# Rebalanced attention schedule: key evacuation split into half-steps, earlier transposes, and a new ACT/DVE division of the transpose copies

A Trainium2 kernel in raw Bass, reviewed for correctness before it was run.

## The reference

~~~python
import numpy as np
import jax
import jax.numpy as jnp
def _softmax(x, axis=-1):
    return jax.nn.softmax(x, axis=axis)
def _gelu(x):
    return jax.nn.gelu(x, approximate=True)
def _silu(x):
    return jax.nn.silu(x)
def _sigmoid(x):
    return jax.nn.sigmoid(x)
def _layernorm(x, axis=-1, eps=1e-05):
    m = jnp.mean(x, axis=axis, keepdims=True)
    v = jnp.var(x, axis=axis, keepdims=True)
    return (x - m) / jnp.sqrt(v + eps)
def _scatter_add(tgt, idx, src, axis=0):
    return tgt.at[idx].add(src)
def _segment_sum(src, seg, n):
    return jax.ops.segment_sum(src, seg, n)
kernel_name = 'mk_rec_standalone_d1_rec_r8_6bdfae'
def setup_inputs(seed: int=0):
    np.random.seed(seed)
    _w = jnp.asarray
    def _rec_inputs():
        import jax
        import jax.numpy as jnp
        _rk = jax.random.key(seed)
        r_M = -0.00340659 + 1.00146 * jax.random.normal(jax.random.fold_in(_rk, 1), (512, 512), jnp.float32)
        r_mask = jax.random.bernoulli(jax.random.fold_in(_rk, 2), 0.8999, (1, 512, 6250))
        return (r_M, r_mask)
    r_M, r_mask = _rec_inputs()
    def _L0_rec_setup():
        import jax, jax.numpy as jnp
        import numpy as np
        HEADS = 8
        DIM_HEADS = 64
        LN_EPS = 1e-05
        def layer_norm(x):
            mu = jnp.mean(x, axis=-1, keepdims=True)
            var = jnp.var(x, axis=-1, keepdims=True)
            return (x - mu) / jnp.sqrt(var + LN_EPS)
        key = jax.random.key(seed)
        ks = jax.random.split(key, 12)
        e, n, M_dim, d = (256, 6250, 512, 256)
        inner = HEADS * DIM_HEADS
        s = lambda fan: 1.0 / np.sqrt(fan)
        return {'M': jax.random.normal(ks[0], (e, M_dim), jnp.float32), 'x': jax.random.normal(ks[1], (n, d), jnp.float32), 'mask': jax.random.bernoulli(ks[2], 0.9, (1, e, n)), 'Wq': jax.random.normal(ks[3], (inner, M_dim), jnp.float32) * s(M_dim), 'Wkv': jax.random.normal(ks[4], (2 * inner, d), jnp.float32) * s(d), 'bkv': jax.random.normal(ks[5], (2 * inner,), jnp.float32) * 0.01, 'Wo': jax.random.normal(ks[6], (M_dim, inner), jnp.float32) * s(inner), 'bo': jax.random.normal(ks[7], (M_dim,), jnp.float32) * 0.01, 'W1': jax.random.normal(ks[8], (4 * M_dim, M_dim), jnp.float32) * s(M_dim), 'b1': jax.random.normal(ks[9], (4 * M_dim,), jnp.float32) * 0.01, 'W2': jax.random.normal(ks[10], (M_dim, 4 * M_dim), jnp.float32) * s(4 * M_dim), 'b2': jax.random.normal(ks[11], (M_dim,), jnp.float32) * 0.01}
    _L0_rec_all = _L0_rec_setup()
    _L0_rec_in = {k: v for k, v in _L0_rec_all.items() if k in ('x', 'Wq', 'Wkv', 'bkv', 'Wo', 'bo', 'W1', 'b1', 'W2', 'b2')}
    del _L0_rec_all
    return {'r_M': r_M, 'r_mask': r_mask, 'L0_rec_x': _L0_rec_in['x'], 'L0_rec_Wq': _L0_rec_in['Wq'], 'L0_rec_Wkv': _L0_rec_in['Wkv'], 'L0_rec_bkv': _L0_rec_in['bkv'], 'L0_rec_Wo': _L0_rec_in['Wo'], 'L0_rec_bo': _L0_rec_in['bo'], 'L0_rec_W1': _L0_rec_in['W1'], 'L0_rec_b1': _L0_rec_in['b1'], 'L0_rec_W2': _L0_rec_in['W2'], 'L0_rec_b2': _L0_rec_in['b2']}
def reference(r_M, r_mask, L0_rec_x, L0_rec_Wq, L0_rec_Wkv, L0_rec_bkv, L0_rec_Wo, L0_rec_bo, L0_rec_W1, L0_rec_b1, L0_rec_W2, L0_rec_b2):
    import jax
    import jax.numpy as jnp
    def _L0_rec_ref(M, x, mask, Wq, Wkv, bkv, Wo, bo, W1, b1, W2, b2):
        import jax, jax.numpy as jnp
        import numpy as np
        HEADS = 8
        DIM_HEADS = 64
        LN_EPS = 1e-05
        def layer_norm(x):
            mu = jnp.mean(x, axis=-1, keepdims=True)
            var = jnp.var(x, axis=-1, keepdims=True)
            return (x - mu) / jnp.sqrt(var + LN_EPS)
        e, M_dim = M.shape
        h, dh = (HEADS, DIM_HEADS)
        q = (M @ Wq.T).reshape(e, h, dh).transpose(1, 0, 2)
        kv = x @ Wkv.T + bkv
        k, v = jnp.split(kv, 2, axis=-1)
        n = x.shape[0]
        k = k.reshape(n, h, dh).transpose(1, 0, 2)
        v = v.reshape(n, h, dh).transpose(1, 0, 2)
        sim = jnp.einsum('hid,hjd->hij', q, k) * dh ** (-0.5)
        sim = jnp.where(mask, sim, -1000000000.0)
        attn = jax.nn.softmax(sim, axis=-1)
        out = jnp.einsum('hij,hjd->hid', attn, v)
        out = out.transpose(1, 0, 2).reshape(e, h * dh)
        out = out @ Wo.T + bo
        m = layer_norm(out + M)
        ffn = jax.nn.relu(m @ W1.T + b1) @ W2.T + b2
        z = layer_norm(ffn + m)
        return z
    y = _L0_rec_ref(r_M, L0_rec_x, r_mask, L0_rec_Wq, L0_rec_Wkv, L0_rec_bkv, L0_rec_Wo, L0_rec_bo, L0_rec_W1, L0_rec_b1, L0_rec_W2, L0_rec_b2)
    return y
_drawn_inputs = setup_inputs
def setup_inputs(seed=0):
    import zlib
    import numpy as np
    out = dict(_drawn_inputs(seed))
    spreads = {}
    factors = {'L0_rec_bkv': 5.271, 'L0_rec_bo': 5.614, 'L0_rec_b1': 8.0, 'L0_rec_b2': 6.723}
    for name, (base, spread) in spreads.items():
        noise = np.random.default_rng([zlib.crc32(name.encode()), seed]).standard_normal(out[name].shape)
        drawn = base * np.exp(spread * noise) if base else spread * noise
        out[name] = jnp.asarray(drawn.astype(out[name].dtype))
    for name, factor in factors.items():
        out[name] = (out[name] * factor).astype(out[name].dtype)
    return out
~~~

## The kernel before

This version passed the check below.

~~~python
from contextlib import ExitStack
import concourse.bass as bass
from concourse import mybir
from concourse.alu_op_type import AluOpType as ALU
ACT = mybir.ActivationFunctionType
F32 = mybir.dt.float32
F32R = mybir.dt.float32r
BF16 = mybir.dt.bfloat16
U8 = mybir.dt.uint8
P = 128
E = 512
N = 6250
D = 256
DM = 512
INNER = 512
HEADS = 8
DH = 64
FF = 2048
QT = E // P
PAIRS = HEADS // 2
U = 2 * QT
KT = 7
CHUNK = KT * P
CHUNKS = -(-N // CHUNK)
NPAD = CHUNKS * CHUNK
HALF = CHUNK // 2
TV = 2 * KT
FT = FF // P
DC = D // P
MC = DM // P
KEYS_AT = 3
BIG = 2.0 ** 100
EPS = 1e-5
HALVES = [(half, to) for half in range(2) for to in range(2)]
SCALE = DH ** -0.5
TERMS = ((0, 0), (0, 1), (1, 0))
Q_SLOTS = PAIRS
V_SLOTS = -(-KT // 2)
PRE = Q_SLOTS + 2
TP_USES = (TV + 1) // 3
BODY = PAIRS * U + V_SLOTS + PAIRS
def chunk_schedule(first, last):
    out = []
    def products(p, start, keys):
        done, keys = start, list(keys)
        out.extend([("T", p, 0), ("T", p, 1)])
        if p + 1 < PAIRS:
            out.append(("E", p + 1, start - 1))
        for k in range(KT):
            if k + 1 < KT:
                out.extend([("T", p, 2 * k + 2), ("T", p, 2 * k + 3)])
            out.extend([("W", p, 2 * k), ("W", p, 2 * k + 1)])
            if k == 1:
                out.append(("Z", p, 0))
            if p + 1 < PAIRS and done < U:
                for _ in range(2):
                    if done < U:
                        out.extend([("S", p + 1, done)])
                        if done > start:
                            out.append(("E", p + 1, done - 1))
                        done += 1
                if done == U:
                    out.append(("E", p + 1, U - 1))
            elif keys and k >= KEYS_AT:
                out.append(("K", keys.pop(0), 0))
    def output(p):
        return [] if first and p < 0 else [("F", p, 0), ("A", p, 0)]
    for p in range(PAIRS):
        keys = (2, 3) if p == 0 else () if p == 1 or last else (PAIRS + p - 2,)
        copy = [] if first and p <= 1 else [("C", p - 2, 0)]
        if p == 1:
            out.extend([("V", 0, 0), *copy, ("S", 1, 0), ("V", 0, 1), *output(-1), ("S", 1, 1), ("E", 1, 0),
                        ("V", 0, 2), ("S", 1, 2), ("E", 1, 1), ("V", 0, 3)])
            if not last:
                out.append(("X", 0, 0))
            start = 3
        else:
            out.extend([("S", p, 0), *copy, ("S", p, 1), ("E", p, 0), *output(p - 2)])
            start = 2
        if first and p == 0:
            for i in range(start, U):
                out.extend([("E", p, i - 1), ("S", p, i)])
            out.extend([("E", p, U - 1)] + [("K", k, 0) for k in keys])
        else:
            products(p - 1, start, keys)
    if last:
        tail = PAIRS - 1
        out.extend([("C", tail - 1, 0), *output(tail - 1)])
        products(tail, U, ())
        out.extend([("C", tail, 0), *output(tail)])
    return out
def build(nc, x, mask, mt, mn, wq, wk, wv, bk, bv, wo, bo, w1, b1, w2, b2, out):
    with ExitStack() as ctx:
        def sb(name, shape, dt, where=ctx):
            return where.enter_context(nc.sbuf_tensor(name, shape, dt))
        def psum(name, shape):
            return ctx.enter_context(nc.psum_tensor(name, shape, F32))
        def sem(name):
            return ctx.enter_context(nc.semaphore(name))
        slot = psum("slot", [P, 2, 2, 512])
        tp = psum("tp", [P, 3, 512])
        outT = psum("outT", [P, 512])
        ident = sb("ident", [P, P], F32)
        q2 = [sb("q2_hi", [P, HEADS, E], F32R), sb("q2_lo", [P, HEADS, E], F32R)]
        acc = sb("acc", [P, PAIRS, QT, P], F32)
        bk_sb = sb("bk_sb", [P, PAIRS], F32)
        bv_sb = sb("bv_sb", [P, PAIRS], F32)
        b1_sb = sb("b1_sb", [P, FT], F32)
        bo_sb = sb("bo_sb", [P, DM], F32)
        b2_sb = sb("b2_sb", [P, DM], F32)
        negmax_old = sb("negmax_old", [P, PAIRS, U], F32)
        negmax = sb("negmax", [P, PAIRS, U], F32)
        drop = sb("drop", [P, PAIRS, U], F32)
        alpha = sb("alpha", [P, PAIRS, U], F32)
        psumrow = sb("psumrow", [P, PAIRS, U], F32)
        total = sb("total", [P, PAIRS, U], F32)
        inv = sb("inv", [P, PAIRS, U], F32)
        att = ctx.enter_context(ExitStack())
        wk2 = [sb("wk_hi", [P, DC, INNER], F32R, att), sb("wk_lo", [P, DC, INNER], F32R, att)]
        wv2 = [sb("wv_hi", [P, DC, INNER], F32R, att), sb("wv_lo", [P, DC, INNER], F32R, att)]
        x_raw = sb("x_raw", [P, DC, CHUNK], F32, att)
        x2 = [sb("x_hi", [P, DC, CHUNK], F32R, att), sb("x_lo", [P, DC, CHUNK], F32R, att)]
        kst = sb("kst", [P, HEADS, CHUNK], F32R, att)
        val = sb("val", [P, KT, INNER], F32, att)
        mask_raw = sb("mask_raw", [P, QT, CHUNK], U8, att)
        lower = sb("lower", [P, QT, CHUNK], BF16, att)
        pT = sb("pT", [P, 4, E], F32, att)
        outT_sb = sb("outT_sb", [P, E], F32, att)
        pro = att.enter_context(ExitStack())
        prob = sb("prob", [P, 2, U, CHUNK], F32, pro)
        pro.close()
        pre = att.enter_context(ExitStack())
        mt_raw = sb("mt_raw", [P, MC, E], F32, pre)
        wq_raw = sb("wq_raw", [P, MC, INNER], F32, pre)
        mt2 = [sb("mt_hi", [P, MC, E], F32R, pre), sb("mt_lo", [P, MC, E], F32R, pre)]
        wq2 = [sb("wq_hi", [P, MC, INNER], F32R, pre), sb("wq_lo", [P, MC, INNER], F32R, pre)]
        wk_raw = sb("wk_raw", [P, DC, INNER], F32, pre)
        wv_raw = sb("wv_raw", [P, DC, INNER], F32, pre)
        pre.close()
        att.close()
        ao2 = [sb("ao_hi", [P, PAIRS, E], F32R), sb("ao_lo", [P, PAIRS, E], F32R)]
        wo_raw = sb("wo_raw", [P, PAIRS, DM], F32)
        wo2 = [sb("wo_hi", [P, PAIRS, DM], F32R), sb("wo_lo", [P, PAIRS, DM], F32R)]
        m_res = sb("m_res", [P, QT, DM], F32)
        norm = sb("norm", [P, QT, DM], F32)
        stats = sb("stats", [P, QT, 6], F32)
        meanvar = sb("meanvar", [P, QT, 2], F32)
        var_eps = sb("var_eps", [P, QT], F32)
        minus_half = sb("minus_half", [P, 1], F32)
        rstd = sb("rstd", [P, QT], F32)
        mT2 = [sb("mT_hi", [P, MC, E], F32R), sb("mT_lo", [P, MC, E], F32R)]
        w1_raw = sb("w1_raw", [P, 2, MC, P], F32)
        w12 = [sb("w1_hi", [P, 2, MC, P], F32R), sb("w1_lo", [P, 2, MC, P], F32R)]
        w2_raw = sb("w2_raw", [P, 2, DM], F32)
        w22 = [sb("w2_hi", [P, 2, DM], F32R), sb("w2_lo", [P, 2, DM], F32R)]
        hid = sb("hid", [P, 2, E], F32)
        hid2 = [sb("hid_hi", [P, 2, E], F32R), sb("hid_lo", [P, 2, E], F32R)]
        mt_in, wq_in, wk_in, wv_in = sem("mt_in"), sem("wq_in"), sem("wk_in"), sem("wv_in")
        x_in, mask_in, bias_in = sem("x_in"), sem("mask_in"), sem("bias_in")
        wo_in, mres_in = sem("wo_in"), sem("mres_in")
        w1_in, w2_in = [sem("w1_in0"), sem("w1_in1")], [sem("w2_in0"), sem("w2_in1")]
        out_done = sem("out_done")
        zeroed, ident_ready = sem("zeroed"), sem("ident_ready")
        mt_hi, wq_hi, wk_hi, wv_hi = sem("mt_hi_s"), sem("wq_hi_s"), sem("wk_hi_s"), sem("wv_hi_s")
        mt_lo, wq_lo, wk_lo, wv_lo = sem("mt_lo_s"), sem("wq_lo_s"), sem("wk_lo_s"), sem("wv_lo_s")
        xhi_ready, xlo_ready = sem("xhi_ready"), sem("xlo_ready")
        filled = [sem("filled0"), sem("filled1")]
        drained = [sem("drained0"), sem("drained1")]
        qhi_done, khi_done = sem("qhi_done"), sem("khi_done")
        lower_ready = sem("lower_ready")
        exp_done = sem("exp_done")
        tp_filled = [sem(f"tp_filled{b}") for b in range(3)]
        tp_copied = [sem(f"tp_copied{b}") for b in range(3)]
        pv_done = sem("pv_done")
        outT_copied = sem("outT_copied")
        acc_scaled = sem("acc_scaled")
        drop_ready, alpha_ready = sem("drop_ready"), sem("alpha_ready")
        total_scaled, stats_kept = sem("total_scaled"), sem("stats_kept")
        inv_ready, norm_ready = sem("inv_ready"), sem("norm_ready")
        aoT_filled, aohi, aolo = sem("aoT_filled"), sem("aohi_s"), sem("aolo_s")
        wohi, wolo, mres_ready = sem("wohi_s"), sem("wolo_s"), sem("mres_ready")
        proj_done, m_ready, ln_step, mres2 = sem("proj_done"), sem("m_ready"), sem("ln_step"), sem("mres2")
        mT_filled, mThi, mTlo = sem("mT_filled"), sem("mThi_s"), sem("mTlo_s")
        w1hi, w1lo, w2hi, w2lo = sem("w1hi_s"), sem("w1lo_s"), sem("w2hi_s"), sem("w2lo_s")
        hid_filled, hidhi, hid_f32, hidlo = sem("hid_filled"), sem("hidhi_s"), sem("hid_f32"), sem("hidlo_s")
        half_ready, var_kept = sem("half_ready"), sem("var_kept")
        var_ready, rstd_ready = sem("var_ready"), sem("rstd_ready")
        down_done, z_ready = sem("down_done"), sem("z_ready")
        def in_register(eng, value):
            return value if isinstance(value, int) else eng.to_reg(value)
        def rows(half):
            return slice(DH * half, DH * half + DH)
        def slot_use(c, i):
            g = PRE + i
            return g % 2, c * (BODY // 2) + g // 2
        def slot_plan(sched):
            plan, i = {}, 0
            for step in sched:
                if step[0] in "SVK":
                    plan[step] = i
                    i += 1
            return plan
        def pair_no(c, p):
            return c * PAIRS + p
        def tp_use(n, i):
            return i % 3, n * TP_USES + i // 3
        def chunks(eng, body):
            body(0, chunk_schedule(True, False))
            mid = chunk_schedule(False, False)
            with eng.Fori(1, CHUNKS - 1) as c:
                body(c, mid)
            body(CHUNKS - 1, chunk_schedule(False, True))
        def hidden_tiles(eng, body):
            for j in range(2):
                body(0, j)
            with eng.Fori(2, FT - 3, 2) as i:
                for j in range(2):
                    body(i, j)
            for j in range(2):
                body(FT - 2, j)
        def per_head(stat, p):
            v = stat[:, p, :].rearrange("p (h t) -> p t h", h=2)
            return v.unsqueeze(3).to_broadcast([P, QT, 2, DH])
        def head(p, h):
            start = P * (p % PAIRS) + DH * h
            return slice(start, start + DH)
        def by_head(t):
            return t.rearrange("p t (h d) -> p t h d", h=2)
        block = ctx.enter_context(nc.Block())
        @block.sync
        def _(sp):
            sp.dma_start(mt_raw[:], mt).then_inc(mt_in, 16)
            sp.dma_start(wq_raw[:], wq).then_inc(wq_in, 16)
            sp.dma_start(wk_raw[:], wk).then_inc(wk_in, 16)
            sp.dma_start(x_raw[:], x[0]).then_inc(x_in, 16)
            sp.dma_start(mask_raw[:], mask[0]).then_inc(mask_in, 16)
            sp.dma_start(bk_sb[:], bk).then_inc(bias_in, 16)
            sp.dma_start(wv_raw[:], wv).then_inc(wv_in, 16)
            sp.dma_start(bv_sb[:], bv).then_inc(bias_in, 16)
            sp.dma_start(b1_sb[:], b1).then_inc(bias_in, 16)
            sp.dma_start(bo_sb[:], bo.to_broadcast([P, DM])).then_inc(bias_in, 16)
            sp.dma_start(b2_sb[:], b2.to_broadcast([P, DM])).then_inc(bias_in, 16)
            with sp.Fori(1, CHUNKS) as c:
                sp.wait_ge(mt_in, 16)
                sp.wait_ge(xhi_ready, c)
                sp.wait_ge(xlo_ready, c)
                sp.wait_ge(lower_ready, c * QT)
                sp.dma_start(x_raw[:], x[bass.ds(c, 1)].rearrange("a p k n -> (a p) k n")).then_inc(x_in, 16)
                sp.dma_start(mask_raw[:], mask[bass.ds(c, 1)].rearrange("a p k n -> (a p) k n")).then_inc(mask_in, 16)
            sp.wait_ge(stats_kept, 2 * CHUNKS * PAIRS)
            sp.wait_ge(tp_copied[2], CHUNKS * PAIRS * TP_USES)
            sp.dma_start(wo_raw[:], wo).then_inc(wo_in, 16)
            sp.dma_start(m_res[:], mn).then_inc(mres_in, 16)
            for j in range(2):
                sp.dma_start(w1_raw[:, j], w1[j]).then_inc(w1_in[j], 16)
                sp.dma_start(w2_raw[:, j], w2[j]).then_inc(w2_in[j], 16)
            with sp.Fori(2, FT - 1, 2) as i:
                for j in range(2):
                    for taken in (w1hi, w1lo, w2hi, w2lo):
                        sp.wait_ge(taken, i - 1 + j)
                    sp.dma_start(w1_raw[:, j], w1[bass.ds(i + j, 1)].rearrange("a p k n -> (a p) k n")).then_inc(w1_in[j], 16)
                    sp.dma_start(w2_raw[:, j], w2[bass.ds(i + j, 1)].rearrange("a p n -> (a p) n")).then_inc(w2_in[j], 16)
            for t in range(QT):
                sp.wait_ge(z_ready, t + 1)
                sp.dma_start(out[t], norm[:, t]).then_inc(out_done, 16)
            sp.wait_ge(out_done, 16 * QT)
        @block.gpsimd
        def _(pool):
            nc.gpsimd.memset(ident[:], 0.0).then_inc(zeroed, 1)
            nc.gpsimd.memset(total[:], 0.0)
            nc.gpsimd.memset(acc[:], 0.0)
            nc.gpsimd.memset(negmax_old[:], 3e38).then_inc(zeroed, 1)
            pool.wait_ge(zeroed, 2)
            nc.gpsimd.affine_select(out=ident[:], in_=ident[:], compare_op=ALU.not_equal, fill=1.0, base=0,
                                    pattern=[[-1, P]], channel_multiplier=1).then_inc(ident_ready, 1)
            def lower_tile(t):
                nc.gpsimd.tensor_scalar(lower[:, t], mask_raw[:, t], -1.0, -BIG, ALU.add, ALU.mult).then_inc(lower_ready, 1)
            pool.wait_ge(x_in, 16)
            pool.wait_ge(xhi_ready, 1)
            nc.gpsimd.tensor_tensor(x2[1][:], x_raw[:], x2[0][:], ALU.subtract).then_inc(xlo_ready, 1)
            pool.wait_ge(mask_in, 16)
            for t in range(QT):
                lower_tile(t)
            pool.wait_ge(wv_hi, 1)
            nc.gpsimd.tensor_tensor(wv2[1][:], wv_raw[:], wv2[0][:], ALU.subtract).then_inc(wv_lo, 1)
            def body(c, sched):
                plan = slot_plan(sched)
                if isinstance(c, int) and c == CHUNKS - 1:
                    pool.wait_ge(lower_ready, CHUNKS * QT)
                    nc.gpsimd.memset(lower[:, :, N - c * CHUNK:], 2 * BIG).then_inc(lower_ready, 1)
                for step in sched:
                    kind, p, i = step
                    if kind == "Z":
                        n, p = pair_no(c, p), p % PAIRS
                        pool.wait_ge(exp_done, n * U + U)
                        nc.gpsimd.tensor_tensor(drop[:, p], negmax[:, p], negmax_old[:, p], ALU.subtract).then_inc(drop_ready, 1)
                        read = in_register(pool, n + 1)
                        pool.wait_ge(zeroed, 2)
                        pool.wait_ge(drop_ready, read)
                        nc.gpsimd.tensor_copy(negmax_old[:, p], negmax[:, p]).then_inc(stats_kept, 1)
                        pool.wait_ge(alpha_ready, n + 1)
                        nc.gpsimd.tensor_tensor(total[:, p], total[:, p], alpha[:, p], ALU.mult).then_inc(total_scaled, 1)
                        pool.wait_ge(total_scaled, n + 1)
                        nc.gpsimd.tensor_tensor(total[:, p], total[:, p], psumrow[:, p], ALU.add).then_inc(stats_kept, 1)
                        if not isinstance(n, int) or n >= PAIRS:
                            pool.wait_ge(tp_copied[2], (n - PAIRS + 1) * TP_USES + 1)
                        nc.gpsimd.tensor_tensor(by_head(acc[:, p]), by_head(acc[:, p]), per_head(alpha, p), ALU.mult).then_inc(acc_scaled, 1)
                    if kind == "X":
                        j, before = slot_use(c, plan[("V", 0, V_SLOTS - 1)])
                        pool.wait_ge(filled[j], before + 1)
                        pool.wait_ge(xhi_ready, c + 2)
                        nc.gpsimd.tensor_tensor(x2[1][:], x_raw[:], x2[0][:], ALU.subtract).then_inc(xlo_ready, 1)
                if not (isinstance(c, int) and c == CHUNKS - 1):
                    pool.wait_ge(mask_in, 16 * (c + 2))
                    for t in range(QT):
                        j, before = slot_use(c, plan[("S", PAIRS - 1, QT + t)])
                        read = in_register(pool, before + 1)
                        pool.wait_ge(zeroed, 2)
                        pool.wait_ge(drained[j], read)
                        lower_tile(t)
            chunks(pool, body)
            pool.wait_ge(wohi, 1)
            nc.gpsimd.tensor_tensor(wo2[1][:], wo_raw[:], wo2[0][:], ALU.subtract).then_inc(wolo, 1)
            pool.wait_ge(mres_in, 16)
            pool.wait_ge(bias_in, 16 * 5)
            nc.gpsimd.tensor_tensor(m_res[:], m_res[:], bo_sb[:].unsqueeze(1).to_broadcast([P, QT, DM]), ALU.add).then_inc(mres_ready, 1)
            def hidden_lo(i, j):
                pool.wait_ge(hidhi, i + j + 1)
                nc.gpsimd.tensor_tensor(hid2[1][:, j], hid[:, j], hid2[0][:, j], ALU.subtract).then_inc(hidlo, 1)
            def inv_deviation(t, before):
                pool.wait_ge(var_ready, before + t + 1)
                nc.gpsimd.tensor_scalar(var_eps[:, t:t + 1], meanvar[:, t, 1:2], EPS, None, ALU.add).then_inc(var_kept, 1)
                pool.wait_ge(var_kept, before + t + 1)
                nc.gpsimd.tensor_tensor(rstd[:, t:t + 1], var_eps[:, t:t + 1], minus_half[:], ALU.pow).then_inc(rstd_ready, 1)
            nc.gpsimd.memset(minus_half[:], -0.5).then_inc(half_ready, 1)
            pool.wait_ge(half_ready, 1)
            for t in range(QT):
                inv_deviation(t, 0)
            for t in range(QT):
                pool.wait_ge(m_ready, t + 1)
                nc.gpsimd.tensor_tensor(m_res[:, t], norm[:, t], b2_sb[:], ALU.add).then_inc(mres2, 1)
            hidden_tiles(pool, hidden_lo)
            for t in range(QT):
                inv_deviation(t, QT)
        @block.scalar
        def _(act):
            act.wait_ge(mt_in, 16)
            nc.scalar.copy(mt2[0][:], mt_raw[:]).then_inc(mt_hi, 1)
            act.wait_ge(wq_in, 16)
            nc.scalar.copy(wq2[0][:], wq_raw[:]).then_inc(wq_hi, 1)
            act.wait_ge(x_in, 16)
            nc.scalar.copy(x2[0][:], x_raw[:]).then_inc(xhi_ready, 1)
            act.wait_ge(wk_in, 16)
            nc.scalar.copy(wk2[0][:], wk_raw[:]).then_inc(wk_hi, 1)
            act.wait_ge(wv_in, 16)
            nc.scalar.copy(wv2[0][:], wv_raw[:]).then_inc(wv_hi, 1)
            for p in range(PAIRS):
                act.wait_ge(filled[p % 2], p // 2 + 1)
                for half, to in HALVES:
                    last = nc.scalar.activation(q2[0][rows(to), 2 * p + half], slot[rows(half), p % 2, 0], ACT.Identity, scale=-SCALE)
                last.then_inc(qhi_done, 1)
            act.wait_ge(bias_in, 16 * 5)
            def keys_hi(p, j):
                for half in range(2):
                    last = nc.scalar.activation(kst[rows(half), 2 * p + half].rearrange("p (b n) -> p b n", b=2),
                                                slot[rows(half), j, :, :HALF], ACT.Identity, bias=bk_sb[rows(half), p:p + 1])
                last.then_inc(khi_done, 1)
            for p in range(2):
                g = Q_SLOTS + p
                act.wait_ge(filled[g % 2], g // 2 + 1)
                keys_hi(p, g % 2)
            def body(c, sched):
                plan = slot_plan(sched)
                for step in sched:
                    kind, p, i = step
                    if kind == "E":
                        j, before = slot_use(c, plan[("S", p, i)])
                        act.wait_ge(drained[j], before + 1)
                        unit = prob[:, p % 2, i]
                        nc.scalar.activation(unit, unit, ACT.Exp, bias=negmax[:, p, i:i + 1], scale=-1.0,
                                             accum_out=psumrow[:, p, i:i + 1]).then_inc(exp_done, 1)
                    if kind == "V":
                        j, before = slot_use(c, plan[step])
                        n = min(2, KT - 2 * i)
                        act.wait_ge(filled[j], before + 1)
                        nc.scalar.copy(val[:, 2 * i:2 * i + n], slot[:, j, :n]).then_inc(drained[j], 1)
                    if kind == "K":
                        j, before = slot_use(c, plan[step])
                        act.wait_ge(filled[j], before + 1)
                        keys_hi(p % PAIRS, j)
                    if kind == "T" and i % 2 == 0:
                        n = pair_no(c, p) * TV + i
                        b, before = tp_use(pair_no(c, p), i)
                        act.wait_ge(tp_filled[b], before + 1)
                        if not isinstance(n, int) or n >= 4:
                            act.wait_ge(pv_done, n - 3)
                        nc.scalar.copy(pT[:, (p * TV + i) % 4], tp[:, b]).then_inc(tp_copied[b], 1)
                    if kind == "C":
                        n = pair_no(c, p)
                        act.wait_ge(pv_done, (n + 1) * TV)
                        if not isinstance(n, int) or n >= 1:
                            act.wait_ge(tp_filled[2], n * TP_USES)
                        nc.scalar.copy(outT_sb[:], outT[:]).then_inc(outT_copied, 1)
                    if kind == "Z":
                        act.wait_ge(drop_ready, pair_no(c, p) + 1)
                        nc.scalar.activation(alpha[:, p % PAIRS], drop[:, p % PAIRS], ACT.Exp).then_inc(alpha_ready, 1)
                    if kind == "X":
                        j, before = slot_use(c, plan[("V", 0, V_SLOTS - 1)])
                        act.wait_ge(filled[j], before + 1)
                        act.wait_ge(x_in, 16 * (c + 2))
                        nc.scalar.copy(x2[0][:], x_raw[:]).then_inc(xhi_ready, 1)
            chunks(act, body)
            act.wait_ge(wo_in, 16)
            nc.scalar.copy(wo2[0][:], wo_raw[:]).then_inc(wohi, 1)
            def up_weights_hi(n, j):
                act.wait_ge(w1_in[j], (n - j) * 8 + 16)
                nc.scalar.copy(w12[0][:, j], w1_raw[:, j]).then_inc(w1hi, 1)
            def down_weights_hi(n, j):
                act.wait_ge(w2_in[j], (n - j) * 8 + 16)
                nc.scalar.copy(w22[0][:, j], w2_raw[:, j]).then_inc(w2hi, 1)
            for p in range(PAIRS):
                act.wait_ge(aoT_filled, p + 1)
                nc.scalar.activation(ao2[0][:, p], tp[:, p % 2], ACT.Identity, bias=bv_sb[:, p:p + 1]).then_inc(aohi, 1)
            up_weights_hi(0, 0)
            up_weights_hi(1, 1)
            down_weights_hi(0, 0)
            for k in range(MC):
                act.wait_ge(mT_filled, k + 1)
                nc.scalar.copy(mT2[0][:, k], tp[:, k % 2]).then_inc(mThi, 1)
            def hidden_f32(i, j):
                n = i + j
                act.wait_ge(hid_filled, n + 1)
                if not isinstance(n, int) or n >= 2:
                    act.wait_ge(hidlo, n - 1)
                nc.scalar.activation(hid[:, j], tp[:, j], ACT.Relu, bias=b1_sb[:, bass.ds(n, 1)]).then_inc(hid_f32, 1)
                if not isinstance(n, int) or n + 2 < FT:
                    up_weights_hi(n + 2, j)
                if not isinstance(n, int) or n + 1 < FT:
                    if not isinstance(n, int) or n > 0:
                        act.wait_ge(down_done, n)
                    down_weights_hi(n + 1, 1 - j)
            hidden_tiles(act, hidden_f32)
        @block.vector
        def _(dve):
            dve.wait_ge(mt_hi, 1)
            nc.vector.tensor_tensor(mt2[1][:], mt_raw[:], mt2[0][:], ALU.subtract).then_inc(mt_lo, 1)
            dve.wait_ge(wq_hi, 1)
            nc.vector.tensor_tensor(wq2[1][:], wq_raw[:], wq2[0][:], ALU.subtract).then_inc(wq_lo, 1)
            dve.wait_ge(wk_hi, 1)
            nc.vector.tensor_tensor(wk2[1][:], wk_raw[:], wk2[0][:], ALU.subtract).then_inc(wk_lo, 1)
            for p in range(PAIRS):
                dve.wait_ge(qhi_done, p + 1)
                for half, to in HALVES:
                    last = nc.vector.scalar_tensor_tensor(out=q2[1][rows(to), 2 * p + half], in0=slot[rows(half), p % 2, 0],
                                                          scalar=-SCALE, in1=q2[0][rows(half), 2 * p + half],
                                                          op0=ALU.mult, op1=ALU.subtract)
                last.then_inc(drained[p % 2], 1)
            dve.wait_ge(bias_in, 16 * 5)
            def keys_lo(p, j):
                for half in range(2):
                    last = nc.vector.scalar_tensor_tensor(
                        out=kst[rows(1 - half), 2 * p + half].rearrange("p (b n) -> p b n", b=2),
                        in0=slot[rows(half), j, :, :HALF], scalar=bk_sb[rows(half), p:p + 1],
                        in1=kst[rows(half), 2 * p + half].rearrange("p (b n) -> p b n", b=2), op0=ALU.add, op1=ALU.subtract)
                last.then_inc(drained[j], 1)
            for p in range(2):
                g = Q_SLOTS + p
                dve.wait_ge(khi_done, p + 1)
                keys_lo(p, g % 2)
            dve.wait_ge(zeroed, 2)
            def body(c, sched):
                plan = slot_plan(sched)
                for step in sched:
                    kind, p, i = step
                    if kind == "S":
                        j, before = slot_use(c, plan[step])
                        t = i % QT
                        final = isinstance(c, int) and c == CHUNKS - 1
                        written = in_register(dve, before + 1)
                        masks = taken = None
                        if p == 0 and (i == 0 if final else i < QT):
                            masks = in_register(dve, CHUNKS * QT + 1 if final else c * QT + t + 1)
                        if i == 0 and (not isinstance(c, int) or c > 0):
                            taken = in_register(dve, 2 * (pair_no(c, p) - PAIRS + 1))
                        dve.wait_ge(zeroed, 2)
                        if masks is not None:
                            dve.wait_ge(lower_ready, masks)
                        if taken is not None:
                            dve.wait_ge(stats_kept, taken)
                        dve.wait_ge(filled[j], written)
                        nc.vector.tensor_tensor_reduce(
                            out=prob[:, p % 2, i].rearrange("p (b n) -> p b n", b=2),
                            in0=slot[:, j, :, :HALF], in1=lower[:, t].rearrange("p (b n) -> p b n", b=2),
                            scale=1.0, scalar=negmax_old[:, p, i:i + 1], op0=ALU.add, op1=ALU.min,
                            accum_out=negmax[:, p, i:i + 1]).then_inc(drained[j], 1)
                    if kind == "K":
                        j, before = slot_use(c, plan[step])
                        dve.wait_ge(khi_done, c * PAIRS + p + 1)
                        keys_lo(p % PAIRS, j)
                    if kind == "T" and i % 2 == 1:
                        n = pair_no(c, p) * TV + i
                        b, before = tp_use(pair_no(c, p), i)
                        dve.wait_ge(tp_filled[b], before + 1)
                        if not isinstance(n, int) or n >= 4:
                            dve.wait_ge(pv_done, n - 3)
                        nc.vector.tensor_copy(pT[:, (p * TV + i) % 4], tp[:, b]).then_inc(tp_copied[b], 1)
                    if kind == "A":
                        n = pair_no(c, p)
                        b, before = tp_use(n, TV)
                        dve.wait_ge(acc_scaled, n + 1)
                        dve.wait_ge(tp_filled[b], before + 1)
                        own = acc[:, p % PAIRS].rearrange("p t n -> p (t n)")
                        nc.vector.tensor_tensor(own, own, tp[:, b], ALU.add).then_inc(tp_copied[b], 1)
            chunks(dve, body)
            dve.wait_ge(stats_kept, 2 * CHUNKS * PAIRS)
            dve.wait_ge(tp_copied[2], CHUNKS * PAIRS * TP_USES)
            nc.vector.reciprocal(inv[:], total[:]).then_inc(inv_ready, 1)
            dve.wait_ge(inv_ready, 1)
            for p in range(PAIRS):
                nc.vector.tensor_tensor(by_head(acc[:, p]), by_head(acc[:, p]), per_head(inv, p), ALU.mult).then_inc(norm_ready, 1)
            for p in range(PAIRS):
                dve.wait_ge(aohi, p + 1)
                nc.vector.scalar_tensor_tensor(out=ao2[1][:, p], in0=tp[:, p % 2], scalar=bv_sb[:, p:p + 1], in1=ao2[0][:, p],
                                               op0=ALU.add, op1=ALU.subtract).then_inc(aolo, 1)
            def layer_norm(t, src, count):
                nc.vector.tensor_tensor(norm[:, t], src, m_res[:, t], ALU.add).then_inc(ln_step, 1)
                dve.wait_ge(ln_step, count + 1)
                nc.vector.bn_stats(stats[:, t], norm[:, t]).then_inc(ln_step, 1)
                dve.wait_ge(ln_step, count + 2)
                nc.vector.bn_aggr(meanvar[:, t], stats[:, t]).then_inc(var_ready, 1)
            def layer_scale(t, before, done):
                dve.wait_ge(rstd_ready, before + t + 1)
                nc.vector.tensor_scalar(norm[:, t], norm[:, t], meanvar[:, t, 0:1], rstd[:, t:t + 1],
                                        ALU.subtract, ALU.mult).then_inc(done, 1)
            def up_weights_lo(n, j):
                dve.wait_ge(w1hi, n + 1)
                nc.vector.tensor_tensor(w12[1][:, j], w1_raw[:, j], w12[0][:, j], ALU.subtract).then_inc(w1lo, 1)
            def down_weights_lo(n, j):
                dve.wait_ge(w2hi, n + 1)
                nc.vector.tensor_tensor(w22[1][:, j], w2_raw[:, j], w22[0][:, j], ALU.subtract).then_inc(w2lo, 1)
            dve.wait_ge(mres_ready, 1)
            for t in range(QT):
                dve.wait_ge(proj_done, t + 1)
                layer_norm(t, slot[:, t // 2, t % 2], 2 * t)
                if t >= 1:
                    layer_scale(t - 1, 0, m_ready)
            layer_scale(QT - 1, 0, m_ready)
            up_weights_lo(0, 0)
            up_weights_lo(1, 1)
            down_weights_lo(0, 0)
            for k in range(MC):
                dve.wait_ge(mThi, k + 1)
                nc.vector.tensor_tensor(mT2[1][:, k], tp[:, k % 2], mT2[0][:, k], ALU.subtract).then_inc(mTlo, 1)
            def hidden_hi(i, j):
                n = i + j
                dve.wait_ge(hid_f32, n + 1)
                nc.vector.tensor_copy(hid2[0][:, j], hid[:, j]).then_inc(hidhi, 1)
                if not isinstance(n, int) or n + 2 < FT:
                    up_weights_lo(n + 2, j)
                if not isinstance(n, int) or n + 1 < FT:
                    down_weights_lo(n + 1, 1 - j)
            hidden_tiles(dve, hidden_hi)
            dve.wait_ge(mres2, QT)
            for t in range(QT):
                dve.wait_ge(down_done, FT)
                layer_norm(t, slot[:, t // 2, t % 2], 2 * (QT + t))
                if t >= 1:
                    layer_scale(t - 1, QT, z_ready)
            layer_scale(QT - 1, QT, z_ready)
        @block.tensor
        def _(pe):
            def products(dst, stationary, moving, terms):
                for n, (a, b, k) in enumerate(terms):
                    last = nc.tensor.matmul(dst, stationary(a, k), moving(b, k), start=(n == 0), stop=(n == len(terms) - 1))
                return last
            def split(width):
                return [(a, b, k) for a, b in TERMS for k in range(width)]
            pe.wait_ge(mt_hi, 1)
            pe.wait_ge(wq_hi, 1)
            pe.wait_ge(mt_lo, 1)
            pe.wait_ge(wq_lo, 1)
            for p in range(PAIRS):
                if p >= 2:
                    pe.wait_ge(drained[p % 2], p // 2)
                products(slot[:, p % 2, 0], lambda a, k: wq2[a][:, k, P * p:P * p + P],
                         lambda b, k: mt2[b][:, k], split(MC)).then_inc(filled[p % 2], 1)
            def keys(p, j):
                for b in range(2):
                    last = products(slot[:, j, b, :HALF], lambda a, k: wk2[a][:, k, P * p:P * p + P],
                                    lambda m, k: x2[m][:, k, b * HALF:b * HALF + HALF], split(DC))
                return last
            pe.wait_ge(wk_hi, 1)
            pe.wait_ge(wk_lo, 1)
            pe.wait_ge(xhi_ready, 1)
            pe.wait_ge(xlo_ready, 1)
            for p in range(2):
                g = Q_SLOTS + p
                pe.wait_ge(drained[g % 2], g // 2)
                keys(p, g % 2).then_inc(filled[g % 2], 1)
            pe.wait_ge(wv_hi, 1)
            pe.wait_ge(wv_lo, 1)
            pe.wait_ge(ident_ready, 1)
            def body(c, sched):
                plan = slot_plan(sched)
                for step in sched:
                    kind, p, i = step
                    if step in plan:
                        j, before = slot_use(c, plan[step])
                        pe.wait_ge(drained[j], before)
                    if kind == "S":
                        h, t = 2 * p + i // QT, i % QT
                        for part in range(2):
                            for b in range(2):
                                last = nc.tensor.matmul(slot[:, j, b, :HALF], q2[part][:, h, P * t:P * t + P],
                                                        kst[:, h, b * HALF:b * HALF + HALF], start=(part == 0), stop=(part == 1))
                        last.then_inc(filled[j], 1)
                    if kind == "V":
                        for n in range(min(2, KT - 2 * i)):
                            kt = 2 * i + n
                            last = products(slot[:, j, n], lambda a, k: x2[a][:, k, P * kt:P * kt + P],
                                            lambda m, k: wv2[m][:, k], split(DC))
                        last.then_inc(filled[j], 1)
                    if kind == "K":
                        if p == PAIRS:
                            pe.wait_ge(xhi_ready, c + 2)
                            pe.wait_ge(xlo_ready, c + 2)
                        keys(p % PAIRS, j).then_inc(filled[j], 1)
                    if kind == "T":
                        kt, h = i // 2, i % 2
                        if kt == 0:
                            pe.wait_ge(exp_done, pair_no(c, p) * U + QT * (h + 1))
                        b, before = tp_use(pair_no(c, p), i)
                        if not isinstance(before, int) or before > 0:
                            pe.wait_ge(tp_copied[b], before)
                        for t in range(QT):
                            last = nc.tensor.transpose(tp[:, b, P * t:P * t + P],
                                                       prob[:, p % 2, QT * h + t, P * kt:P * kt + P], ident[:])
                        last.then_inc(tp_filled[b], 1)
                    if kind == "W":
                        kt, h = i // 2, i % 2
                        if i == 0:
                            if p == 0:
                                for v in (V_SLOTS - 2, V_SLOTS - 1):
                                    vj, v_before = slot_use(c, plan[("V", 0, v)])
                                    pe.wait_ge(drained[vj], v_before + 1)
                            if not isinstance(c, int) or pair_no(c, p) > 0:
                                pe.wait_ge(outT_copied, pair_no(c, p))
                        b, before = tp_use(pair_no(c, p), i)
                        pe.wait_ge(tp_copied[b], before + 1)
                        nc.tensor.matmul(outT[DH * h:DH * h + DH], val[:, kt, head(p, h)],
                                         pT[:, (p * TV + i) % 4], start=(kt == 0), stop=(kt == KT - 1)).then_inc(pv_done, 1)
                    if kind == "F":
                        n = pair_no(c, p)
                        b, before = tp_use(n, TV)
                        pe.wait_ge(outT_copied, n + 1)
                        pe.wait_ge(tp_copied[b], before)
                        for t in range(QT):
                            last = nc.tensor.transpose(tp[:, b, P * t:P * t + P], outT_sb[:, P * t:P * t + P], ident[:])
                        last.then_inc(tp_filled[b], 1)
            chunks(pe, body)
            for p in range(PAIRS):
                pe.wait_ge(norm_ready, p + 1)
                if p >= 2:
                    pe.wait_ge(aolo, p - 1)
                for t in range(QT):
                    last = nc.tensor.transpose(tp[:, p % 2, P * t:P * t + P], acc[:, p, t], ident[:])
                last.then_inc(aoT_filled, 1)
            pe.wait_ge(wohi, 1)
            pe.wait_ge(wolo, 1)
            pe.wait_ge(aolo, PAIRS)
            for t in range(QT):
                products(slot[:, t // 2, t % 2], lambda a, k: ao2[a][:, k, P * t:P * t + P],
                         lambda b, k: wo2[b][:, k], split(PAIRS)).then_inc(proj_done, 1)
            pe.wait_ge(m_ready, QT)
            for k in range(MC):
                if k >= 2:
                    pe.wait_ge(mTlo, k - 1)
                for t in range(QT):
                    last = nc.tensor.transpose(tp[:, k % 2, P * t:P * t + P], norm[:, t, P * k:P * k + P], ident[:])
                last.then_inc(mT_filled, 1)
            def up(n, j):
                pe.wait_ge(w1lo, n + 1)
                if not isinstance(n, int) or n >= 2:
                    pe.wait_ge(hid_f32, n - 1)
                products(tp[:, j], lambda a, k: w12[a][:, j, k], lambda b, k: mT2[b][:, k], split(MC)).then_inc(hid_filled, 1)
            def down(n, j, first, last_one):
                pe.wait_ge(w2lo, n + 1)
                pe.wait_ge(hidlo, n + 1)
                for t in range(QT):
                    for i, (a, b) in enumerate(TERMS):
                        last = nc.tensor.matmul(slot[:, t // 2, t % 2], hid2[a][:, j, P * t:P * t + P], w22[b][:, j],
                                                start=first and i == 0, stop=last_one and i == len(TERMS) - 1)
                last.then_inc(down_done, 1)
            pe.wait_ge(mTlo, MC)
            up(0, 0)
            up(1, 1)
            down(0, 0, True, False)
            with pe.Fori(2, FT - 1, 2) as i:
                up(i, 0)
                down(i - 1, 1, False, False)
                up(i + 1, 1)
                down(i, 0, False, False)
            down(FT - 1, 1, False, True)
def layouts(a):
    import numpy as np
    x = np.zeros((NPAD, D), np.float32)
    x[:N] = a["L0_rec_x"]
    mask = np.zeros((E, NPAD), bool)
    mask[:, :N] = a["r_mask"].reshape(E, N)
    m = a["r_M"]
    wkv = a["L0_rec_Wkv"]
    bkv = a["L0_rec_bkv"]
    def rows(w, k):
        return w.T.reshape(k, P, -1).transpose(1, 0, 2)
    return {
        "x": x.reshape(CHUNKS, CHUNK, DC, P).transpose(0, 3, 2, 1),
        "mask": mask.reshape(QT, P, CHUNKS, CHUNK).transpose(2, 1, 0, 3),
        "mt": rows(m, MC),
        "mn": m.reshape(QT, P, DM).transpose(1, 0, 2),
        "wq": rows(a["L0_rec_Wq"], MC),
        "wk": rows(wkv[:INNER], DC),
        "wv": rows(wkv[INNER:], DC),
        "bk": bkv[:INNER].reshape(PAIRS, P).T,
        "bv": bkv[INNER:].reshape(PAIRS, P).T,
        "wo": rows(a["L0_rec_Wo"], PAIRS),
        "bo": a["L0_rec_bo"].reshape(1, DM),
        "w1": a["L0_rec_W1"].reshape(FT, P, MC, P).transpose(0, 3, 2, 1),
        "b1": a["L0_rec_b1"].reshape(FT, P).T,
        "w2": a["L0_rec_W2"].T.reshape(FT, P, DM),
        "b2": a["L0_rec_b2"].reshape(1, DM),
    }
def kernel(**inputs):
    import numpy as np
    import concourse.bacc as bacc
    from concourse.bass_utils import run_bass_kernel_spmd
    arrays = {f"in_{k}": np.ascontiguousarray(v) for k, v in layouts({k: np.asarray(v) for k, v in inputs.items()}).items()}
    nc = bacc.Bacc("TRN2", target_bir_lowering=False, num_devices=1)
    aps = {k[3:]: nc.dram_tensor(k, v.shape, mybir.dt.from_np(v.dtype), kind="ExternalInput").ap() for k, v in arrays.items()}
    out = nc.dram_tensor("out_z", (QT, P, DM), F32, kind="ExternalOutput").ap()
    build(nc, **aps, out=out)
    r = run_bass_kernel_spmd(nc, [arrays], core_ids=[0])
    return r.results[0]["out_z"].reshape(E, DM)
~~~

## The change

The change smooths the per-chunk schedule so that ScalarE and VectorE are not held up by long steps. The evacuation of a key slot is split into a PE step K, two ScalarE steps H and two VectorE steps L, which are spread over the last iterations of the product loop. The first transposes of a pair are issued before the exponentials of the next pair. A table, ACT_COPIES, gives ScalarE eight of the fourteen transpose copies and VectorE six.

~~~diff
--- before.py
+++ after.py
@@ -36,20 +36,26 @@
 TERMS = ((0, 0), (0, 1), (1, 0))
 Q_SLOTS = PAIRS
 V_SLOTS = -(-KT // 2)
 PRE = Q_SLOTS + 2
+ACT_COPIES = (0, 1, 2, 4, 6, 8, 10, 12)
 TP_USES = (TV + 1) // 3
 BODY = PAIRS * U + V_SLOTS + PAIRS
 def chunk_schedule(first, last):
     out = []
-    def products(p, start, keys):
-        done, keys = start, list(keys)
-        out.extend([("T", p, 0), ("T", p, 1)])
+    def products(p, start, keys, ahead):
+        done = start
+        parts = [[("K", k, 0), ("H", k, 0)] if i == 0 else [("H", k, 1), ("L", k, 0)] if i == 1 else [("L", k, 1)]
+                 for k in keys for i in range(3)]
+        while ahead < 2:
+            out.append(("T", p, ahead))
+            ahead += 1
         if p + 1 < PAIRS:
             out.append(("E", p + 1, start - 1))
         for k in range(KT):
-            if k + 1 < KT:
-                out.extend([("T", p, 2 * k + 2), ("T", p, 2 * k + 3)])
+            while ahead < min(TV, 2 * k + 4):
+                out.append(("T", p, ahead))
+                ahead += 1
             out.extend([("W", p, 2 * k), ("W", p, 2 * k + 1)])
             if k == 1:
                 out.append(("Z", p, 0))
             if p + 1 < PAIRS and done < U:
@@ -60,34 +66,41 @@
                             out.append(("E", p + 1, done - 1))
                         done += 1
                 if done == U:
                     out.append(("E", p + 1, U - 1))
-            elif keys and k >= KEYS_AT:
-                out.append(("K", keys.pop(0), 0))
+            elif k >= KEYS_AT:
+                for _ in range(len(keys)):
+                    if parts:
+                        out.extend(parts.pop(0))
+        for part in parts:
+            out.extend(part)
     def output(p):
         return [] if first and p < 0 else [("F", p, 0), ("A", p, 0)]
     for p in range(PAIRS):
         keys = (2, 3) if p == 0 else () if p == 1 or last else (PAIRS + p - 2,)
         copy = [] if first and p <= 1 else [("C", p - 2, 0)]
         if p == 1:
-            out.extend([("V", 0, 0), *copy, ("S", 1, 0), ("V", 0, 1), *output(-1), ("S", 1, 1), ("E", 1, 0),
-                        ("V", 0, 2), ("S", 1, 2), ("E", 1, 1), ("V", 0, 3)])
+            out.extend([("V", 0, 0), *copy, ("S", 1, 0), *output(-1), ("T", 0, 0),
+                        ("V", 0, 1), ("S", 1, 1), ("E", 1, 0), ("T", 0, 1),
+                        ("V", 0, 2), ("S", 1, 2), ("E", 1, 1), ("T", 0, 2), ("V", 0, 3)])
             if not last:
                 out.append(("X", 0, 0))
-            start = 3
+            products(0, 3, keys, 3)
+            continue
+        out.extend([("S", p, 0), *copy, *output(p - 2), ("S", p, 1)])
+        if first and p == 0:
+            for i in range(2, U):
+                out.extend([("E", p, i - 2), ("S", p, i)])
+            out.extend([("E", p, U - 2), ("E", p, U - 1)])
+            for k in keys:
+                out.extend([("K", k, 0), ("H", k, 0), ("H", k, 1), ("L", k, 0), ("L", k, 1)])
         else:
-            out.extend([("S", p, 0), *copy, ("S", p, 1), ("E", p, 0), *output(p - 2)])
-            start = 2
-        if first and p == 0:
-            for i in range(start, U):
-                out.extend([("E", p, i - 1), ("S", p, i)])
-            out.extend([("E", p, U - 1)] + [("K", k, 0) for k in keys])
-        else:
-            products(p - 1, start, keys)
+            out.extend([("T", p - 1, 0), ("T", p - 1, 1), ("E", p, 0)])
+            products(p - 1, 2, keys, 2)
     if last:
         tail = PAIRS - 1
         out.extend([("C", tail - 1, 0), *output(tail - 1)])
-        products(tail, U, ())
+        products(tail, U, (), 0)
         out.extend([("C", tail, 0), *output(tail)])
     return out
 def build(nc, x, mask, mt, mn, wq, wk, wv, bk, bv, wo, bo, w1, b1, w2, b2, out):
     with ExitStack() as ctx:
@@ -359,17 +372,16 @@
                 for half, to in HALVES:
                     last = nc.scalar.activation(q2[0][rows(to), 2 * p + half], slot[rows(half), p % 2, 0], ACT.Identity, scale=-SCALE)
                 last.then_inc(qhi_done, 1)
             act.wait_ge(bias_in, 16 * 5)
-            def keys_hi(p, j):
-                for half in range(2):
-                    last = nc.scalar.activation(kst[rows(half), 2 * p + half].rearrange("p (b n) -> p b n", b=2),
-                                                slot[rows(half), j, :, :HALF], ACT.Identity, bias=bk_sb[rows(half), p:p + 1])
-                last.then_inc(khi_done, 1)
+            def keys_hi(p, j, half):
+                nc.scalar.activation(kst[rows(half), 2 * p + half].rearrange("p (b n) -> p b n", b=2),
+                                     slot[rows(half), j, :, :HALF], ACT.Identity, bias=bk_sb[rows(half), p:p + 1]).then_inc(khi_done, 1)
             for p in range(2):
                 g = Q_SLOTS + p
                 act.wait_ge(filled[g % 2], g // 2 + 1)
-                keys_hi(p, g % 2)
+                for half in range(2):
+                    keys_hi(p, g % 2, half)
             def body(c, sched):
                 plan = slot_plan(sched)
                 for step in sched:
                     kind, p, i = step
@@ -383,13 +395,14 @@
                         j, before = slot_use(c, plan[step])
                         n = min(2, KT - 2 * i)
                         act.wait_ge(filled[j], before + 1)
                         nc.scalar.copy(val[:, 2 * i:2 * i + n], slot[:, j, :n]).then_inc(drained[j], 1)
-                    if kind == "K":
-                        j, before = slot_use(c, plan[step])
-                        act.wait_ge(filled[j], before + 1)
-                        keys_hi(p % PAIRS, j)
-                    if kind == "T" and i % 2 == 0:
+                    if kind == "H":
+                        j, before = slot_use(c, plan[("K", p, 0)])
+                        if i == 0:
+                            act.wait_ge(filled[j], before + 1)
+                        keys_hi(p % PAIRS, j, i)
+                    if kind == "T" and i in ACT_COPIES:
                         n = pair_no(c, p) * TV + i
                         b, before = tp_use(pair_no(c, p), i)
                         act.wait_ge(tp_filled[b], before + 1)
                         if not isinstance(n, int) or n >= 4:
@@ -455,19 +468,20 @@
                                                           scalar=-SCALE, in1=q2[0][rows(half), 2 * p + half],
                                                           op0=ALU.mult, op1=ALU.subtract)
                 last.then_inc(drained[p % 2], 1)
             dve.wait_ge(bias_in, 16 * 5)
-            def keys_lo(p, j):
-                for half in range(2):
-                    last = nc.vector.scalar_tensor_tensor(
-                        out=kst[rows(1 - half), 2 * p + half].rearrange("p (b n) -> p b n", b=2),
-                        in0=slot[rows(half), j, :, :HALF], scalar=bk_sb[rows(half), p:p + 1],
-                        in1=kst[rows(half), 2 * p + half].rearrange("p (b n) -> p b n", b=2), op0=ALU.add, op1=ALU.subtract)
-                last.then_inc(drained[j], 1)
+            def keys_lo(p, j, half):
+                lo = nc.vector.scalar_tensor_tensor(
+                    out=kst[rows(1 - half), 2 * p + half].rearrange("p (b n) -> p b n", b=2),
+                    in0=slot[rows(half), j, :, :HALF], scalar=bk_sb[rows(half), p:p + 1],
+                    in1=kst[rows(half), 2 * p + half].rearrange("p (b n) -> p b n", b=2), op0=ALU.add, op1=ALU.subtract)
+                if half == 1:
+                    lo.then_inc(drained[j], 1)
             for p in range(2):
                 g = Q_SLOTS + p
-                dve.wait_ge(khi_done, p + 1)
-                keys_lo(p, g % 2)
+                dve.wait_ge(khi_done, 2 * p + 2)
+                for half in range(2):
+                    keys_lo(p, g % 2, half)
             dve.wait_ge(zeroed, 2)
             def body(c, sched):
                 plan = slot_plan(sched)
                 for step in sched:
@@ -492,13 +506,13 @@
                             out=prob[:, p % 2, i].rearrange("p (b n) -> p b n", b=2),
                             in0=slot[:, j, :, :HALF], in1=lower[:, t].rearrange("p (b n) -> p b n", b=2),
                             scale=1.0, scalar=negmax_old[:, p, i:i + 1], op0=ALU.add, op1=ALU.min,
                             accum_out=negmax[:, p, i:i + 1]).then_inc(drained[j], 1)
-                    if kind == "K":
-                        j, before = slot_use(c, plan[step])
-                        dve.wait_ge(khi_done, c * PAIRS + p + 1)
-                        keys_lo(p % PAIRS, j)
-                    if kind == "T" and i % 2 == 1:
+                    if kind == "L":
+                        j, before = slot_use(c, plan[("K", p, 0)])
+                        dve.wait_ge(khi_done, 2 * (c * PAIRS + p) + 2)
+                        keys_lo(p % PAIRS, j, i)
+                    if kind == "T" and i not in ACT_COPIES:
                         n = pair_no(c, p) * TV + i
                         b, before = tp_use(pair_no(c, p), i)
                         dve.wait_ge(tp_filled[b], before + 1)
                         if not isinstance(n, int) or n >= 4:
~~~

## The check

The check is the build for the chip, then a run in the instruction-level simulator with its race detector on. The run must end, and the outputs must be finite and agree with the reference within bounds. The ways it can end:

A. it passes
B. a data race: two accesses to the same memory (SBUF, PSUM or DRAM) that nothing orders, a PSUM bank conflict among them
C. a semaphore race: a wait that different increments can meet, or an increment or clear that is not ordered with a wait and can change what the wait sees
D. deadlock or hang: instructions wait on each other for ever, whether the build finds the cycle, the simulator stops, or the run times out
E. NaN or inf turns up in an output or on the way
F. wrong values: finite, but they differ from the reference by more than the check allows
G. a read of memory that was never written or still holds another tile's data, or an access out of bounds
H. the build refuses the kernel: no space, an operand or instruction that the hardware rules do not allow, or a check of the builder such as low-precision accumulation
I. the chip stops the program with an error

## The review, before the run

All engines but SP walk the same list. There is no deadlock if every wait is met by an earlier list entry, or by an earlier engine within the same entry.

**Schedule contents.**
- With `start=2`, the two explicit S steps and k=0..2 emit S0..S7. E0 is explicit, E1 comes from `start - 1`, and E2..E7 follow. Each appears once.
- Phase 1 (`products(0, 3, keys, 3)`) gives S3..S7, E2..E7 and T3..T13. T0..T2 are issued before it.
- The tail starts with `ahead=0` and emits all fourteen T.
- Keys (2,3) make six parts, consumed two per k at k=3,4,5. A single key is consumed at k=3,4,5. Nothing is lost.
- `slot_plan` still counts only S, V and K: 32+4+4 = 40 = BODY. H and L look up `("K", p, 0)`, which is always present.

**khi_done.** It now rises twice per key, both times on ACT. The prologue waits are 2 and 4. K2 in chunk 0 waits for 2·2+2 = 6. In chunk 6, 4+6·8 = 52 increments come before K2, which waits for 2·26+2 = 54. Correct.

**Key slot.** The Trainium skill's PSUM page says two engines on the same bank and quadrant collide, even when both only read. L0 waits for both H halves, so ACT has left the slot before DVE reads it. H1 has no `filled` wait of its own, but it follows H0 on ACT.

`drained[j]` rises only on L1, which follows L0 on DVE. L1 always precedes the next use of slot j in the list: K3 takes the other slot, and V0, S(1,0) or S(p,1) takes the same slot later. S on a pair's keys is covered too:
- K4 is proven drained by S(3,1).
- K5 is proven drained by S(0,1) of the next chunk.
- K2 and K3 are proven drained by V0 and S(1,0).

Overwriting `kst` is safe because H waits for the K fill, which PE issues after the old S matmuls.

**tp banks.** Only i=1 changes engine, from DVE to ACT. Bank 1 is now copied by ACT, ACT, DVE, ACT, DVE. Each copy needs its own `tp_filled`, and each fill needs the previous `tp_copied`, so increments from different engines stay in a chain. F(n-2) still precedes T(n-1,2) on bank 2 in every phase, phase 1 included, since `*output(-1)` stands before `("T", 0, 0)`. Pool's wait `(n - PAIRS + 1) * TP_USES + 1` still lands on the ACT copy of i=2, after A(n-4).

**pT.** Odd slots now have two writers, which is the place that deserves the least trust. Copy n waits for `pv_done` ≥ n-3, so product n-4 is done, and that product waited for the earlier copy. For example, DVE's i=5 follows W1, which waited for ACT's i=1. T(2k+3) needs W(2k-1), which is earlier in the list. No WAW race or cycle.

**C, F, A moved before S(p,1).** C needs all W of that pair, issued in the preceding phase. F needs C and the DVE copy of T11. A needs Z of its pair. All are earlier. W(p,0) still follows C(p-1).

**prob.** S(p) fills follow all T(p-2) in PE order. In chunk 0's phase 0, E lags S by one more step, but its `drained` wait is a lower bound, and later increments on that slot are chained behind the earlier ones. T0 and T1 need `exp_done` from the preceding phase's E steps.

**val, x2, statistics.** W(0,0) still waits for V2 and V3. X still waits for the V3 fill. S's `stats_kept` wait still guards negmax and psumrow.

**Exit.** A(27) brings `tp_copied[2]` to 7·4·5 = 140, which SP and DVE wait for. The last ACT and DVE reads of tp banks 0 and 1 are known to PE through W(12) and W(13).

**Build and numerics.** Shapes, dtypes and allocations are unchanged. `2 * (c * PAIRS + p) + 2` uses the same register arithmetic as the `taken` count. Both copy paths move fp32 unchanged.

Chances: A 92%, B 2%, C 2%, D 2%, E 0.3%, F 0.7%, G 0.3%, H 0.5%, I 0.2%.

Forecast: A

## The result

The version passed the check.

## Which parts matter

Each of these was run through the same check:

- the change without its part at lines 459 to 500 (from `def keys_lo(p, j):`) of the kernel before: failed with a data race ("PsumBankConflict: PSUM bank conflict (core 0): DVE READ(slot) and the earlier Activation READ(slot) both use PSUM bank 0, partitions 64-95, and nothing orders them: the earlier instruction is Activation instruction #23 and engine DVE is only synchronized with Activation instructions through #22. Two engines may not access one 2048-byte PSUM bank within the same 32-partition quadrant at the same time, reads included and whether or not their bytes overlap (here partitions 64-127 on Activation and 64-127 on DVE): the bank is one single-ported RAM per partit")

## Why

**Key slot: two engines read the same PSUM banks.** For each key step, ScalarE runs two activations and VectorE two `scalar_tensor_tensor` instructions on the same `slot` banks. Both engines only read there, and that already counts as a conflict within one bank and quadrant.

What orders them is the counter. Each half now ends in `.then_inc(khi_done, 1)`, so a key adds two. VectorE waits for `2 * p + 2` in the prologue and `2 * (c * PAIRS + p) + 2` in the body, which is both halves of that key.

The run without the VectorE part decides this. There the two increments per key remain, but the wait goes back to `dve.wait_ge(khi_done, p + 1)`. For the first prologue key that is 1, which half 0 alone satisfies. VectorE can then reach its half 1, partitions 64-127, while ScalarE may still be reading its own half 1.

The tool named ScalarE instruction #23, with VectorE synchronized only through #22. Five copies, sixteen query activations and two key activations make 23. So #22 and #23 are half 0 and half 1 of that key, if the count starts at 1 and leaves out waits. Bank 0 also fits: key 0 uses `g = 4`, hence slot 0.

**Slot release.** `if half == 1:` guards the only increment of `drained[j]` in `keys_lo`. PE refills the slot after `pe.wait_ge(drained[j], before)`, and L1 follows L0 on VectorE. An increment on both halves would have let PE refill early and shifted every later count (not run).

**Slot counting.** H and L are extra list entries, but `slot_plan` counts only `"SVK"`. Each chunk but the last keeps 32 + 4 + 4 = 40 uses, which is `BODY`; the last has only two K steps, so 38, and no chunk follows it. H and L look up `("K", p, 0)`, so they address the slot that K filled. Counting them would have added four places per key: `j` keeps its parity, but the use count `before` of every later S, V and K step in the chunk would be too high (not run).

**Copies that changed engine.** Only i = 1 moves, from VectorE to ScalarE, so odd `pT` places gain a second writer. Copy n waits for `pv_done` of n-3, which means product n-4 has finished, and that product waited for its own copy through `tp_copied[b]`. VectorE's i = 5 is therefore behind ScalarE's i = 1. Both engines test the same tuple, `i in ACT_COPIES` and `i not in ACT_COPIES`, so each transpose is copied exactly once.

**Transposes issued earlier.** T(n,2) and F(n-1) share bank 2. In every phase F and A of the previous pair stand before that T in the list: `*output(-1)` before `("T", 0, 0)` in phase 1, `*output(p - 2)` before T(p-1,0) elsewhere, and `*output(tail - 1)` before the tail. PE's wait on `tp_copied[2]` can then be met by work already listed. Putting T2 ahead of F would have made PE wait for an A whose F came later in PE's own order (not run).

**What is not settled.** Only one part was left out in a run. It covered the `keys_lo` split, the VectorE wait counts, the L step and VectorE's transpose test together. The report shows the key-slot conflict and gives no verdict on the others. The reordering, `ACT_COPIES` on its own and the `slot_plan` argument rest on reading plus the pass of the whole change.

## On a chip

The pass does not show that the rebalanced schedule is faster, or that the split between ScalarE and VectorE matches their real costs on a chip; nothing shown measures it.

## The review in hindsight

The forecast was right. The deciding step was "L0 waits for both H halves, so ACT has left the slot before DVE reads it", backed by the `khi_done` arithmetic: prologue waits of 2 and 4, then 6 in chunk 0 and 54 in chunk 6. The run without the VectorE part failed at this hand-off, with the old wait met by one half. The review also stated beforehand that two readers of one bank and quadrant collide, which is the kind of conflict the tool reported.

It named the `pT` places with two writers as deserving the least trust and closed them through `pv_done`. No run tests that place alone, so the ranking is neither confirmed nor refuted.

## What to carry to other kernels

When a step is split and each piece now raises a semaphore, recompute every wait on it: a wait left at the old count can be met by the first piece alone. Count PSUM reads as conflicts too, because two engines reading one bank and quadrant need an order even though nobody writes. Change the producer's increments and the consumer's thresholds together, and check the first prologue use as well as the loop body.
